# A change to a kernel

A Trainium2 kernel in raw Bass. Each change is traced through the code before it is run; then its result is given, and at the end why.

## The inputs

From the reference program:

~~~python
kernel_name = 'mk_adaln_d1_jaxref_r8_c516b9'
~~~

The reference program's inputs, by name, type and shape:

~~~text
L0_attn_x: float32 [2, 512, 256]
L0_attn_in_proj_w: float32 [1288, 256]
L0_attn_conv_w: float32 [768, 1, 4]
L0_attn_conv_b: float32 [768]
L0_attn_A_log: float32 [8]
L0_attn_D: float32 [8]
L0_attn_dt_bias: float32 [8]
L0_attn_norm_w: float32 [512]
L0_attn_out_proj_w: float32 [256, 512]
L0_ffn_Wg: float32 [256, 8]
L0_ffn_W1: float32 [8, 256, 352]
L0_ffn_W3: float32 [8, 256, 352]
L0_ffn_W2: float32 [8, 352, 256]
L0_ffn_sw1: float32 [256, 352]
L0_ffn_sw3: float32 [256, 352]
L0_ffn_sw2: float32 [352, 256]
L0_c: float32 [2, 256]
L0_wmod: float32 [256, 1536]
~~~

## The kernel

This version passes the check below. Parts that the changes do not touch are left out, as marked.

~~~python
from contextlib import ExitStack
import concourse.bass as bass
from concourse import mybir
P = 128
D = 256
KD = D // P
NB = 2
L = 512
NT = NB * L // P
TB = L // P
DI = 512
MD = DI // P
NH = 8
HD = DI // NH
NS = 128
Q = 64
NQ = P // Q
TAPS = 4
MC = MD + 2
DPROJ = 2 * DI + 2 * NS + NH
NE = 8
EB = 4
CAP = NB * L // NE
HID = 352
JH = 3
HJ = [0, P, HID - P]
DUP = HJ[1] + P - HJ[2]
EPS = 1e-5
C_CW = 0
C_CB = C_CW + MC * TAPS
C_NW = C_CB + MC
C_D = C_NW + MD
C_AL = C_D + MD
C_DB = C_AL + NH
C_C = C_DB + NH
C_WG = C_C + KD * NB
NPACK = C_WG + KD * NE
SA, CA, GA, SB, CB, GB = range(6)
def build(nc, x, in_w, out_w, pack, wmod, w1, w3, w2, sw1, sw3, sw2, out):
    f32, f32r, bf16, i32 = mybir.dt.float32, mybir.dt.float32r, mybir.dt.bfloat16, mybir.dt.int32
    ALU, ACT, AX = mybir.AluOpType, mybir.ActivationFunctionType, mybir.AxisListType
    mod_rows = nc.dram_tensor("mod_rows", (NB, 4, D), f32, kind="Internal").ap()
    xd = nc.dram_tensor("xd", (NE * CAP + NB * L, D), f32, kind="Internal").ap()
    oe = nc.dram_tensor("oe", (NE * CAP, D), f32, kind="Internal").ap()
    with ExitStack() as ctx:
        def sb(name, shape, dt=f32):
            return ctx.enter_context(nc.sbuf_tensor(name, shape, dt))
        def sem(name):
            return ctx.enter_context(nc.semaphore(name))
        ident = sb("ident", [P, P])
# ... lines 51 to 56 left out
        ones_b = sb("ones_b", [P, P], bf16)
        neg_half = sb("neg_half", [P, NH])
        euler = sb("euler", [P, NT * NH])
        rank = sb("rank", [P, TB, NE])
        slot0 = sb("slot0", [P, TB, NE])
        spill = sb("spill", [P, NT])
        zero = sb("zero", [P, D])
        pk = sb("pk", [P, NPACK])
        xs = sb("xs", [P, NT, D])
        wm = sb("wm", [P, KD, 6 * D])
        shw1 = sb("shw1", [P, KD, HID])
        shw3 = sb("shw3", [P, KD, HID])
        shw2 = sb("shw2", [P, JH, D])
        ew1 = sb("ew1", [P, EB, KD, HID])
        ew3 = sb("ew3", [P, EB, KD, HID])
        ew2 = sb("ew2", [P, EB, JH, D])
        sc = sb("sc", [P, KD * NB])
        mcol = sb("mcol", [P, 2 * NB * KD])
        mrow = sb("mrow", [P, NB, 4, D])
        shw2g = sb("shw2g", [P, NB, JH, D])
        stats = sb("stats", [P, NT, 6])
        stats2 = sb("stats2", [P, 6])
        mv = sb("mv", [P, NT, 2])
        ve = sb("ve", [P, NT])
        rstd = sb("rstd", [P, NT])
        mv2 = sb("mv2", [P, NT, 2])
        ve2 = sb("ve2", [P, NT])
        rstd2 = sb("rstd2", [P, NT])
        xn = sb("xn", [P, NT, D])
        h2 = xn
        cent = sb("cent", [P, D])
        hT = sb("hT", [P, KD, NB * L])
        acc = sb("acc", [P, 3, L])
        xcT = sb("xcT", [P, MC, NB * L])
        zs = sb("zs", [P, MD, NB * L])
        NDT = NT * NH
# ... lines 93 to 117 left out
        cnts = sb("cnts", [P, NT, NE])
        cnt = sb("cnt", [P, NT])
        keep = sb("keep", [P, NT])
        flat = sb("flat", [P, NT])
        dlt = sb("dlt", [P, NT])
        dest = sb("dest", [P, NT], i32)
        src = sb("src", [P, NT], i32)
        ex = sb("ex", [P, NT, NE])
        es = sb("es", [P, NT])
        gate = sb("gate", [P, NT])
        sg = acc
        shact = wm_flat.rearrange("p (j n) -> p j n", j=JH)
        eact = sb("eact", [P, 2, HID])
        xg = zs[:, 0:2, :].rearrange("p m (e d) -> p (m e) d", d=D)
        oes = zs[:, 2:4, :].rearrange("p m (e d) -> p (m e) d", d=D)
        gath = xcT[:, 0:2, :].rearrange("p m (t d) -> p (m t) d", d=D)
        res = xcT[:, 2:4, :].rearrange("p m (t d) -> p (m t) d", d=D)
        with ExitStack() as mixer:
            def sb_mixer(name, shape):
                return mixer.enter_context(nc.sbuf_tensor(name, shape, f32))
            win = sb_mixer("win", [P, KD, DPROJ])
# ... lines 139 to 160 left out
        bank = [ctx.enter_context(nc.psum_tensor(f"bank{i}", [P, 512], f32))[:, :] for i in range(8)]
        SEG, ST, X, BG, YD, YOFF, YT, MISC = range(8)
# ... lines 163 to 171 left out
        g_ps = bank[BG][:, P:P + Q]
        h2T_ps = bank[BG][:, P + Q:P + Q + D]
        up_bank = [(0, 1), (5, 6)]
        down_bank = [3, 4]
        xdT_ps = bank[MISC][:, 0:KD * P]
        actT_ps = bank[X][:, 0:JH * P]
        sd_bank = [0, 1, 5, 6]
        s_pack, s_x = sem("pack_in"), [sem(f"x{t}_in") for t in range(NT)]
        s_wma, s_wmb = sem("wmod_a_in"), sem("wmod_b_in")
        s_winx, s_winz = sem("winx_in"), sem("winz_in")
        s_wo, s_shw, s_sh2 = sem("wo_in"), sem("shared_up_in"), sem("shared_down_in")
        s_ewu = [sem(f"expert{e}_up_in") for e in range(NE)]
        s_ewd = [sem(f"expert{e}_down_in") for e in range(NE)]
        s_rowout, s_rowin = sem("mod_rows_out"), sem("mod_rows_in")
        s_zeroed, s_scat, s_xg = sem("xd_zeroed"), sem("scattered"), [sem(f"slots{q}_in") for q in range(NE // 2)]
        s_oeout, s_gath, s_out = sem("expert_out"), [sem(f"gathered{t}") for t in range(NT)], sem("stored")
# ... lines 188 to 193 left out
        s_sq, s_h2T = sem("y_squared"), sem("h2T")
# ... lines 195 to 199 left out
        s_ve, s_xn, s_mcol, s_conv = sem("variance"), sem("x_normed"), sem("mod_cols"), sem("conv_done")
        s_nabs, s_dt, s_wog = sem("neg_abs"), sem("time_steps"), sem("wo_gated")
        s_m, s_xdt, s_gm = sem("m_matrix"), sem("x_dt"), sem("g_masked")
        s_yoffe, s_y, s_st = sem("yoff_scaled"), sem("y_sum"), sem("states")
        s_sqs, s_cent = sem("squares_summed"), sem("x_centred")
        s_ydx, s_rv, s_x1, s_ve2, s_h2 = sem("y_plus_dx"), sem("mean_square"), sem("x1"), sem("variance2"), sem("h2_rows")
        s_sh, s_oh, s_dest, s_gate = sem("logits_shifted"), sem("one_hot"), sem("slots"), sem("gates")
        s_pre = sem("shared_added")
        s_act, s_oes, s_fin = sem("up_act"), sem("expert_rows"), sem("final_rows")
        p_mc, p_mt, p_hT, p_dt, p_proj = sem("p_mod_cols"), sem("p_mod_rows"), sem("p_hT"), sem("p_dt"), sem("p_proj")
        p_small, p_xtok, p_bg, p_seg = sem("p_small"), sem("p_x_tokens"), sem("p_b_g"), sem("p_seg")
        p_yd, p_yoff, p_st, p_yT, p_ssq, p_out = sem("p_y_diag"), sem("p_y_off"), sem("p_state"), sem("p_yT"), sem("p_sum_squares"), sem("p_out")
        p_h2T, p_lg, p_pos = sem("p_h2T"), sem("p_logits"), sem("p_positions")
        p_actT = sem("p_act_T")
        p_up, p_xdT, p_dn, p_sd = sem("p_up"), sem("p_slots_T"), sem("p_down"), sem("p_shared_down")
        block = ctx.enter_context(nc.Block())
        def tok(c):
            return slice(c * P, (c + 1) * P)
        def seq(b):
            return slice(b * L, (b + 1) * L)
        def decays_before(c, q):
            return NQ * c + q + 1 - (c // TB + 1)
        PROJ = [0, 1, MC, 2, 3, MC + 1, 4, 5, MC + 2, MC + 3]
        NPROJ = MC + MD
        def place(b, q):
            return b * NPROJ + PROJ.index(q)
        UPS = [("shared", b, j) for b in range(NB) for j in range(JH)] + [("expert", e, 0) for e in range(NE)]
        NSH = NB * JH
        @block.sync
        def _(sp):
# ... lines 230 to 234 left out
            for t in range(TB):
                sp.dma_start(xs[:, t, :], xv[:, t, :]).then_inc(s_x[t], 16)
            sp.dma_start(win[:, :, DI:DPROJ], wiv[:, :, DI:DPROJ]).then_inc(s_winx, 16)
            for t in range(TB, NT):
                sp.dma_start(xs[:, t, :], xv[:, t, :]).then_inc(s_x[t], 16)
            sp.dma_start(wm[:, :, 2 * D:6 * D], wmv[:, :, 2 * D:6 * D]).then_inc(s_wmb, 16)
            sp.dma_start(win[:, :, 0:DI], wiv[:, :, 0:DI]).then_inc(s_winz, 16)
# ... lines 242 to 246 left out
            sp.wait_ge(s_rowout, 16)
            sp.dma_start(mrow[:, :, :, :].rearrange("p b a d -> p (b a d)"),
                         mod_rows.rearrange("b q d -> (b q d)").partition_broadcast(P)).then_inc(s_rowin, 16)
            sp.dma_start(shw2[:, 0:2, :], sw2[0:2 * P, :].rearrange("(j p) n -> p j n", p=P)).then_inc(s_sh2, 16)
            sp.dma_start(shw2[DUP:P, 2, :], sw2[2 * P:HID, :]).then_inc(s_sh2, 16)
            sp.wait_ge(s_const, 1)
            for e in range(NE):
                sp.dma_start(xd[e * CAP:(e + 1) * CAP, :], zero[:, :]).then_inc(s_zeroed, 16)
            sp.wait_ge(s_pad, 1)
            def load_up(e):
                q = e % EB
                if e >= EB:
                    sp.wait_ge(s_wr, 2 * (e - EB + 1))
                sp.dma_start(ew1[:, q, :, :], w1[e].rearrange("(k p) n -> p k n", p=P)).then_inc(s_ewu[e], 16)
                sp.dma_start(ew3[:, q, :, :], w3[e].rearrange("(k p) n -> p k n", p=P)).then_inc(s_ewu[e], 16)
            def load_down(e):
                q = e % EB
                if e >= EB:
                    sp.wait_ge(s_w2, e - EB + 1)
                sp.dma_start(ew2[:, q, 0:2, :], w2[e, 0:2 * P, :].rearrange("(j p) n -> p j n", p=P)).then_inc(s_ewd[e], 16)
                sp.dma_start(ew2[DUP:P, q, 2, :], w2[e, 2 * P:HID, :]).then_inc(s_ewd[e], 16)
            for e in range(EB):
                load_up(e)
                load_down(e)
            sp.wait_ge(s_scat, 16 * NT)
            for q in range(NE // 2):
                sp.dma_start(xg[:, 2 * q:2 * q + 2, :],
                             xd[2 * q * CAP:(2 * q + 2) * CAP, :].rearrange("(e p) d -> p e d", p=P)).then_inc(s_xg[q], 16)
            load_up(EB)
            load_up(EB + 1)
            load_down(EB)
            load_down(EB + 1)
            load_up(EB + 2)
            load_up(EB + 3)
            for e in range(NE):
                if e in (1, 2):
                    load_down(EB + e + 1)
                sp.wait_ge(s_oes, e + 1)
                sp.dma_start(oe[e * CAP:(e + 1) * CAP, :], oes[:, e, :]).then_inc(s_oeout, 16)
            ov = out.rearrange("b (t p) d -> (b t) p d", p=P)
            for t in range(NT):
                sp.wait_ge(s_fin, t + 1)
                sp.dma_start(ov[t], res[:, t, :]).then_inc(s_out, 16)
            sp.wait_ge(s_out, 16 * NT)
        @block.gpsimd
        def _(pool):
            chained = [0]
            def then_wait(ins):
                chained[0] += 1
                ins.then_inc(s_pc, 1)
                pool.wait_ge(s_pc, chained[0])
            pool.memset(zero[:, :], 0.0)
            pool.memset(neg_half[:, :], -0.5)
            pool.memset(euler[:, :], 2.718281828459045)
            pool.memset(ones_b[:, :], 1.0)
            pool.memset(ones[:, :], 1.0)
            pool.memset(half[:, :, :], 1.0)
            then_wait(pool.memset(ident[:, :], 0.0))
            pool.affine_select(out=ident[:, :], in_=ident[:, :], compare_op=ALU.not_equal, fill=1.0,
# ... lines 306 to 318 left out
            pool.affine_select(out=half[:, :, :], in_=half[:, :, :], compare_op=ALU.is_ge, fill=0.0, base=Q - 1,
                               pattern=[[Q, NQ], [0, P]], channel_multiplier=-1)
            then_wait(pool.affine_select(out=le2v, in_=le2v, compare_op=ALU.is_ge, fill=0.0, base=0,
                                         pattern=[[-Q, NQ], [0, Q]], channel_multiplier=1))
            pool.tensor_tensor(le[:, :], le2[:, 0:Q], le2[:, Q:P], ALU.add)
# ... lines 324 to 327 left out
            pool.iota(spill[:, :], pattern=[[P, NT]], base=NE * CAP, channel_multiplier=1,
                      allow_small_or_imprecise_dtypes=True).then_inc(s_const, 1)
            for b in range(NB):
                pool.wait_ge(s_ve, b + 1)
# ... lines 332 to 352 left out
            def masked_a(c):
                if c >= 2:
                    pool.wait_ge(p_seg, c - 1)
                pool.tensor_tensor(al[:, c % 2, :, :], le[:, :].unsqueeze(1).to_broadcast([P, NH, Q]),
                                   a[:, c, :].unsqueeze(2).to_broadcast([P, NH, Q]), ALU.mult).then_inc(s_al, 1)
            def rest_decay(c):
                pool.wait_ge(s_xdt, c + 1)
                pool.wait_ge(s_dec, c // TB + 1)
                if c >= 2:
                    pool.wait_ge(p_st, NQ * (c - 1))
                pool.tensor_tensor(xdd[:, c % 2, :].rearrange("p (h d) -> p h d", h=NH),
                                   xdt[:, c % 2, :].rearrange("p (h d) -> p h d", h=NH),
                                   dec[:, c // TB, 1, c % TB, :].unsqueeze(2).to_broadcast([P, NH, HD]),
                                   ALU.mult).then_inc(s_xdd, 1)
# ... lines 367 to 375 left out
            def gated(c):
                pool.wait_ge(s_ydx, c + 1)
                pool.wait_ge(s_zs, MD * (c // TB + 1))
                if c >= 2:
                    pool.wait_ge(p_out, c - 1)
                pool.tensor_tensor(yg[:, c % 2, :, :], ydx[:, c % 2, :, :], zs[:, :, tok(c)], ALU.mult).then_inc(s_yg, 1)
            pool.wait_ge(s_dt, 1)
            masked_a(0)
# ... lines 384 to 391 left out
            def rrms(c):
                pool.wait_ge(s_rv, c + 1)
                pool.tensor_tensor(rr[:, c:c + 1], rv[:, c:c + 1], neg_half[:, 0:1], ALU.pow).then_inc(s_rr, 1)
            def norm2(c):
                pool.wait_ge(s_ve2, c + 1)
                pool.tensor_tensor(rstd2[:, c:c + 1], ve2[:, c:c + 1], neg_half[:, 0:1], ALU.pow).then_inc(s_rstd2, 1)
            def scatter(b):
                pool.wait_ge(s_dest, b + 1)
                pool.wait_ge(s_zeroed, 16 * NE)
                for t in range(b * TB, (b + 1) * TB):
                    pool.indirect_dma_start(out=xd, out_offset=bass.IndirectOffsetOnAxis(ap=dest[:, t:t + 1], axis=0),
                                            in_=h2[:, t, :], in_offset=None).then_inc(s_scat, 16)
            rest_decay(0)
            rest_decay(1)
            for c in range(NT):
                decayed_state(c, 1)
                if c + 1 < NT:
                    if c == 0:
# ... lines 410 to 428 left out
            norm2(NT - 1)
            def down_weights_rest(e):
                pool.wait_ge(s_w2h, e + 1)
                pool.tensor_tensor(w2r[:, e % 2, :, :], ew2[:, e % EB, :, :], w2h[:, e % 2, :, :],
                                   ALU.subtract).then_inc(s_w2, 1)
            scatter(0)
            scatter(1)
            for e in range(NE):
                down_weights_rest(e)
            pool.wait_ge(s_oeout, 16 * NE)
            for t in range(NT):
                pool.indirect_dma_start(out=gath[:, t, :], out_offset=None, in_=oe,
                                        in_offset=bass.IndirectOffsetOnAxis(ap=src[:, t:t + 1], axis=0)).then_inc(s_gath[t], 16)
        @block.scalar
        def _(act):
            act.wait_ge(s_pack, 16)
            act.activation(sc[:, :], pk[:, C_C:C_C + KD * NB], ACT.Silu).then_inc(s_sc, 1)
            act.wait_ge(s_mcol, 1)
            def hT_out(b):
# ... lines 448 to 462 left out
            def conv_silu(i):
                b, m = divmod(i, MC)
                act.wait_ge(s_conv, i + 1)
                act.activation(xcT[:, m, seq(b)], acc[:, i % 3, :], ACT.Silu).then_inc(s_xc, 1)
            def z_silu(b, m):
                n = place(b, MC + m)
                act.wait_ge(p_proj, n + 1)
                act.activation(zs[:, m, seq(b)], bank[proj_bank[n % 4]], ACT.Silu).then_inc(s_zs, 1)
            hT_out(0)
            for b in range(NB):
# ... lines 473 to 490 left out
            def decays(b):
                act.wait_ge(p_small, b + 1)
                act.activation(dec[:, b, :, :, :].rearrange("p q t h -> p (q t h)"), small_ps, ACT.Exp).then_inc(s_dec, 1)
            def decay_matrix(c):
                act.wait_ge(p_seg, c + 1)
                if c >= 2:
                    act.wait_ge(p_yd, c - 1)
                act.activation(lm[:, c % 2, :, :].rearrange("p h l -> p (h l)"),
                               bank[SEG], ACT.Exp).then_inc(s_l, 1)
            def b_tokens(c):
                act.wait_ge(p_bg, c + 1)
                if c >= 2:
                    act.wait_ge(p_st, NQ * (c - 1))
                act.activation(btok[:, c % 2, :], b_ps, ACT.Copy).then_inc(s_btok, 1)
            def heads_scaled(out, ps, scale):
                for h in range(NH):
                    cols = slice(h * HD, (h + 1) * HD)
                    ins = act.activation(out[:, cols], ps[:, cols], ACT.Copy, scale=scale[:, h:h + 1])
                return ins
            def y_off(c):
                act.wait_ge(p_yoff, c + 1)
                if c >= 1:
                    act.wait_ge(s_y, c)
                heads_scaled(yoff, bank[YOFF], dec[:, c // TB, 0, c % TB, :]).then_inc(s_yoffe, 1)
            def y_squared(c):
                act.wait_ge(s_yg, c + 1)
                if c >= 2:
                    act.wait_ge(s_sqs, c - 1)
                act.activation(sq[:, c % 2, :, :].rearrange("p m n -> p (m n)"),
                               yg[:, c % 2, :, :].rearrange("p m n -> p (m n)"), ACT.Square).then_inc(s_sq, 1)
            def h2T_out(t):
                act.wait_ge(p_h2T, t + 1)
                act.activation(h2T[:, :, tok(t)], h2T_ps.rearrange("p (k n) -> p k n", k=KD), ACT.Copy).then_inc(s_h2T, 1)
            def up_silu(u):
                kind, e, j = UPS[u]
                act.wait_ge(p_up, u + 1)
                if u >= 2:
                    act.wait_ge(s_act, u - 1)
                n = L if kind == "shared" else HID
                act.activation(sg[:, u % 2, 0:n], bank[up_bank[u % 2][0]][:, 0:n], ACT.Silu).then_inc(s_sg, 1)
            def up_weights_high(e):
# ... lines 532 to 536 left out
                for high, w in ((w1h, ew1), (w3h, ew3)):
                    act.activation(high[:, e % 2, :, :].rearrange("p k n -> p (k n)"),
                                   w[:, e % EB, :, :].rearrange("p k n -> p (k n)"), ACT.Copy).then_inc(s_wh, 1)
            def down_weights_high(e):
                act.wait_ge(s_ewd[e], 32)
# ... lines 542 to 544 left out
                act.activation(w2h[:, e % 2, :, :].rearrange("p j n -> p (j n)"),
                               ew2[:, e % EB, :, :].rearrange("p j n -> p (j n)"), ACT.Copy).then_inc(s_w2h, 1)
            def slots_high(e):
                act.wait_ge(p_xdT, e + 1)
                if e >= 2:
                    act.wait_ge(p_up, NSH + e - 1)
                act.activation(xdh[:, e % 2, :, :].rearrange("p k n -> p (k n)"), xdT_ps, ACT.Copy).then_inc(s_xdh, 1)
            def act_high(e):
                act.wait_ge(p_actT, e + 1)
                if e >= 2:
                    act.wait_ge(p_dn, e - 1)
                act.activation(acth[:, e % 2, :, :].rearrange("p j n -> p (j n)"), actT_ps, ACT.Copy).then_inc(s_ah, 1)
# ... lines 557 to 597 left out
        def _(dve):
            vec = nc.vector
            chained = [0]
            def then_wait(ins):
                chained[0] += 1
                ins.then_inc(s_vc, 1)
                dve.wait_ge(s_vc, chained[0])
# ... lines 605 to 664 left out
            def gated_out_weights(b):
                dve.wait_ge(s_rowin, 16)
                dve.wait_ge(s_wo, 16)
                for m in range(MD):
                    vec.scalar_tensor_tensor(wog[:, b, m, :], wo[:, m, :], pk[:, C_NW + m:C_NW + m + 1],
                                             mrow[:, b, 0, :], ALU.mult, ALU.mult).then_inc(s_wog, 1)
            def x_dt(c):
                dve.wait_ge(p_xtok, c + 1)
                if c >= 2:
                    dve.wait_ge(p_yd, c - 1)
                    dve.wait_ge(s_xdd, c - 1)
                vec.tensor_tensor(xdt[:, c % 2, :].rearrange("p (h d) -> p h d", h=NH),
                                  bank[X].rearrange("p (h d) -> p h d", h=NH),
                                  dt[:, c, :].unsqueeze(2).to_broadcast([P, NH, HD]), ALU.mult).then_inc(s_xdt, 1)
            def g_masked(c):
                dve.wait_ge(s_btok, c + 1)
                vec.tensor_tensor(gm[:, c % 2, :], g_ps, le[:, :], ALU.mult).then_inc(s_gm, 1)
            def m_matrix(c):
                dve.wait_ge(s_l, c + 1)
                dve.wait_ge(s_gm, c + 1)
                vec.tensor_tensor(lm[:, c % 2, :, :], lm[:, c % 2, :, :],
                                  gm[:, c % 2, :].unsqueeze(1).to_broadcast([P, NH, Q]), ALU.mult).then_inc(s_m, 1)
            def y_sum(c):
                dve.wait_ge(s_yoffe, c + 1)
                dve.wait_ge(p_yd, c + 1)
                if c >= 2:
                    dve.wait_ge(p_yT, c - 1)
                vec.tensor_tensor(y[:, c % 2, :], yoff, bank[YD], ALU.add).then_inc(s_y, 1)
            def state(c, q):
                dve.wait_ge(p_st, NQ * c + q + 1)
# ... lines 695 to 699 left out
                dve.wait_ge(s_sdec, decays_before(c, q))
                vec.tensor_tensor(st[:, c % 2, q, :], stdec[:, q, :], bank[ST], ALU.add).then_inc(s_st, 1)
            def y_plus_dx(c):
                dve.wait_ge(p_yT, c + 1)
# ... lines 704 to 709 left out
            def squares_summed(t):
# ... lines 711 to 713 left out
                vec.tensor_reduce(sqs[:, t % 2, :], sq[:, t % 2, :, :].rearrange("p m n -> p n m"),
                                  AX.X, ALU.add).then_inc(s_sqs, 1)
            def mean_square(t):
                dve.wait_ge(p_ssq, t + 1)
                vec.tensor_scalar(rv[:, t:t + 1], ssq_ps[:, t:t + 1], 1.0 / DI, EPS, ALU.mult, ALU.add).then_inc(s_rv, 1)
            def x1_stats(t):
                dve.wait_ge(s_rr, t + 1)
                vec.scalar_tensor_tensor(xs[:, t, :], out_ps, rr[:, t:t + 1], xs[:, t, :],
                                         ALU.mult, ALU.add).then_inc(s_x1, 1)
                dve.wait_ge(s_x1, t + 1)
                then_wait(vec.bn_stats(stats2[:, :], xs[:, t, :]))
                then_wait(vec.bn_aggr(mv2[:, t, :], stats2[:, :]))
                vec.tensor_scalar(ve2[:, t:t + 1], mv2[:, t, 1:2], EPS, None, ALU.add).then_inc(s_ve2, 1)
                vec.scalar_tensor_tensor(cent[:, :], xs[:, t, :], mv2[:, t, 0:1], mrow[:, t // TB, CB - GA, :],
                                         ALU.subtract, ALU.mult).then_inc(s_cent, 1)
            def h2_rows(t):
                dve.wait_ge(s_cent, t + 1)
                dve.wait_ge(s_rstd2, t + 1)
                vec.scalar_tensor_tensor(h2[:, t, :], cent[:, :], rstd2[:, t:t + 1], mrow[:, t // TB, SB - GA, :],
                                         ALU.mult, ALU.add).then_inc(s_h2, 1)
            def route(b):
                ts, n = slice(b * TB, (b + 1) * TB), [P, TB, NE]
                lg = lg_ps.rearrange("p (t e) -> p t e", e=NE)[:, ts, :]
                dve.wait_ge(p_lg, (b + 1) * TB)
                if b == 0:
                    dve.wait_ge(s_h2T, TB + 1)
                then_wait(vec.tensor_reduce(mx[:, ts], lg, AX.X, ALU.max))
                ins = vec.tensor_tensor(sh[:, ts, :], lg, mx[:, ts].unsqueeze(2).to_broadcast(n), ALU.subtract)
                ins.then_inc(s_sh, 1)
                dve.wait_ge(s_sh, b + 1)
                then_wait(vec.scalar_tensor_tensor(cand[:, ts, :], sh[:, ts, :], 0.0, rank[:, :, :], ALU.is_ge, ALU.mult))
                then_wait(vec.tensor_reduce(best[:, ts], cand[:, ts, :], AX.X, ALU.max))
                then_wait(vec.tensor_tensor(oh[:, ts, :], cand[:, ts, :], best[:, ts].unsqueeze(2).to_broadcast(n), ALU.is_equal))
                for t in range(b * TB, (b + 1) * TB):
                    if t == 0:
# ... lines 749 to 751 left out
                    if t % TB < TB - 1:
                        then_wait(ins)
                ins.then_inc(s_oh, 1)
                then_wait(vec.tensor_tensor(offs[:, ts, :], oh[:, ts, :], slot0[:, :, :], ALU.mult))
                then_wait(vec.tensor_reduce(off[:, ts], offs[:, ts, :], AX.X, ALU.add))
            def slots(b):
                ts = slice(b * TB, (b + 1) * TB)
                dve.wait_ge(p_pos, b + 1)
                then_wait(vec.tensor_tensor(cnts[:, ts, :], pos_ps.rearrange("p (t e) -> p t e", e=NE)[:, ts, :],
                                            oh[:, ts, :], ALU.mult))
                then_wait(vec.tensor_reduce(cnt[:, ts], cnts[:, ts, :], AX.X, ALU.add))
                vec.tensor_scalar(keep[:, ts], cnt[:, ts], float(CAP), None, ALU.is_le)
                then_wait(vec.tensor_tensor(flat[:, ts], cnt[:, ts], off[:, ts], ALU.add))
                then_wait(vec.tensor_tensor(dlt[:, ts], flat[:, ts], spill[:, ts], ALU.subtract))
                then_wait(vec.tensor_tensor(dlt[:, ts], dlt[:, ts], keep[:, ts], ALU.mult))
                vec.tensor_tensor(src[:, ts], flat[:, ts], keep[:, ts], ALU.mult)
                vec.tensor_tensor(dest[:, ts], dlt[:, ts], spill[:, ts], ALU.add).then_inc(s_dest, 1)
            dve.wait_ge(s_const, 1)
            x_dt(0)
            g_masked(0)
            x_dt(1)
            g_masked(1)
# ... lines 774 to 794 left out
            def up_act(u):
                kind, e, j = UPS[u]
                dve.wait_ge(s_sg, u + 1)
                g, w = bank[up_bank[u % 2][1]], sg[:, u % 2, :]
                if kind == "shared":
                    vec.tensor_tensor(shact[:, j, seq(e)], w, g, ALU.mult).then_inc(s_act, 1)
                else:
                    if e >= 2:
                        dve.wait_ge(p_actT, e - 1)
                    vec.tensor_tensor(eact[:, e % 2, :], w[:, 0:HID], g[:, 0:HID], ALU.mult).then_inc(s_act, 1)
            squares_summed(NT - 2)
            y_plus_dx(NT - 1)
# ... lines 807 to 819 left out
            def up_weights_rest(e):
                for i, (rest, high, w) in enumerate(((w1r, w1h, ew1), (w3r, w3h, ew3))):
                    dve.wait_ge(s_wh, 2 * e + i + 1)
                    vec.tensor_tensor(rest[:, e % 2, :, :], w[:, e % EB, :, :], high[:, e % 2, :, :],
                                      ALU.subtract).then_inc(s_wr, 1)
            def slots_rest(e):
                dve.wait_ge(s_xdh, e + 1)
                vec.tensor_tensor(xdr[:, e % 2, :, :].rearrange("p k n -> p (k n)"), xdT_ps,
                                  xdh[:, e % 2, :, :].rearrange("p k n -> p (k n)"), ALU.subtract).then_inc(s_xdr, 1)
            def act_rest(e):
                dve.wait_ge(s_ah, e + 1)
                vec.tensor_tensor(actr[:, e % 2, :, :].rearrange("p j n -> p (j n)"), actT_ps,
                                  acth[:, e % 2, :, :].rearrange("p j n -> p (j n)"), ALU.subtract).then_inc(s_ar, 1)
            def expert_rows(e):
                dve.wait_ge(p_dn, e + 1)
                vec.tensor_copy(oes[:, e, :], bank[down_bank[e % 2]][:, 0:D]).then_inc(s_oes, 1)
            for u in range(2, NSH):
                up_act(u)
                if u < 4:
                    up_weights_rest(u - 2)
            slots_rest(0)
            for e in range(NE):
                if e + 1 < NE:
                    slots_rest(e + 1)
                up_act(NSH + e)
                if e >= 1:
                    act_rest(e - 1)
                if e >= 2:
                    expert_rows(e - 2)
                if e + 2 < NE:
                    up_weights_rest(e + 2)
            act_rest(NE - 1)
            expert_rows(NE - 2)
            expert_rows(NE - 1)
            def shared_added(t):
                dve.wait_ge(p_sd, t + 1)
                vec.tensor_tensor(res[:, t, :], xs[:, t, :], bank[sd_bank[t % 4]][:, 0:D], ALU.add).then_inc(s_pre, 1)
            for t in range(2):
                shared_added(t)
            dve.wait_ge(s_ex, 1)
            then_wait(vec.tensor_reduce(es[:, :], ex[:, :, :], AX.X, ALU.add))
            then_wait(vec.reciprocal(gate[:, :], es[:, :]))
            then_wait(vec.tensor_tensor(gate[:, :], gate[:, :], keep[:, :], ALU.mult))
            shared_added(2)
            for t in range(NT):
                dve.wait_ge(s_gath[t], 16)
                then_wait(vec.scalar_tensor_tensor(gath[:, t, :], gath[:, t, :], gate[:, t:t + 1],
                                                   mrow[:, t // TB, GB - GA, :], ALU.mult, ALU.mult))
                dve.wait_ge(s_pre, t + 1)
                vec.tensor_tensor(res[:, t, :], res[:, t, :], gath[:, t, :], ALU.add).then_inc(s_fin, 1)
                if t + 3 < NT:
                    shared_added(t + 3)
        @block.tensor
        def _(pe):
            mm = pe.matmul
            pe.wait_ge(s_sc, 1)
            def transposed_x(b):
                for i in range(TB):
# ... lines 878 to 931 left out
            def small(b):
                if b == 0:
                    pe.wait_ge(s_dt, 1)
                    pe.wait_ge(s_mraw, 2)
                else:
                    pe.wait_ge(s_ydx, TB - 2)
                n = TB * NH
                rhs = a[:, b * TB:(b + 1) * TB, :].rearrange("p t h -> p (t h)")
                for q, lhs in enumerate((le2[:, :], gt2[:, :], half[:, 0, :], half[:, 1, :])):
                    ins = mm(small_ps[:, q * n:(q + 1) * n], lhs, rhs, start=True, stop=True)
                ins.then_inc(p_small, 1)
            def prep(c):
# ... lines 944 to 955 left out
                if c >= 5:
                    pe.wait_ge(s_h2T, c - 4)
                pe.transpose(b_ps, xcT[:, MD, tok(c)], ident[:, :])
                for q in range(NQ):
# ... lines 960 to 965 left out
                mm(bank[SEG], gt2[:, :], al[:, c % 2, :, :].rearrange("p h l -> p (h l)"),
                   start=True, stop=True).then_inc(p_seg, 1)
            def state_sum(c, q):
                pe.wait_ge(s_btok, c + 1)
# ... lines 970 to 972 left out
                rows = slice(q * Q, (q + 1) * Q)
                mm(bank[ST], btok[rows, c % 2, :], xdd[rows, c % 2, :], start=True, stop=True).then_inc(p_st, 1)
            def off_diagonal(c):
                if c == 0:
# ... lines 977 to 1014 left out
            def sum_squares(c):
                pe.wait_ge(s_sqs, c + 1)
                if c >= 1:
                    pe.wait_ge(s_x1, c)
                mm(ssq_ps[:, c:c + 1], sqs[:, c % 2, :], ones[:, 0:1], start=True, stop=True).then_inc(p_ssq, 1)
            def h2_transposed(t):
                pe.wait_ge(s_h2, t + 1)
                pe.wait_ge(s_gm, min(t + 5, NT))
                if t >= 1:
                    pe.wait_ge(s_h2T, t)
                if t > TB:
                    pe.wait_ge(s_sh, 1)
                for k in range(KD):
                    ins = pe.transpose(h2T_ps[:, k * P:(k + 1) * P], h2[:, t, k * P:(k + 1) * P], ident[:, :])
                ins.then_inc(p_h2T, 1)
            def logits(t):
                pe.wait_ge(s_h2T, t + 1)
                pe.wait_ge(s_gm, min(t + 6, NT))
                if t >= TB:
                    pe.wait_ge(s_sh, 1)
                for k in range(KD):
                    ins = mm(lg_ps[:, t * NE:(t + 1) * NE], h2T[:, k, tok(t)], pk[:, C_WG + k * NE:C_WG + (k + 1) * NE],
                             start=(k == 0), stop=(k == KD - 1))
                ins.then_inc(p_lg, 1)
            def positions(b):
                pe.wait_ge(s_oh, b + 1)
                pe.wait_ge(s_y, NT)
                if b == 1:
                    pe.wait_ge(s_dest, 1)
                n = TB * NE
                ps = pos_ps[:, b * n:(b + 1) * n]
                ts = slice(b * TB, (b + 1) * TB)
                mm(ps, le_b[:, :], oh[:, ts, :].rearrange("p t e -> p (t e)"), start=True, stop=False)
                mm(ps, ones_b[:, :], pre[:, ts, :].rearrange("p t e -> p (t e)"), start=False, stop=True).then_inc(p_pos, 1)
            def up_shared(u, q):
                _, b, j = UPS[u]
                if q == 0:
                    if u == 0:
                        pe.wait_ge(s_shw, 32)
                        pe.wait_ge(s_l, NT)
                        pe.wait_ge(s_st, NQ * NT)
                    if u == 1:
                        pe.wait_ge(s_yoffe, NT)
                        pe.wait_ge(s_ydx, NT)
                    if u >= 2:
                        pe.wait_ge(s_act, u - 1)
                    pe.wait_ge(s_h2T, TB * (b + 1))
                w = (shw1, shw3)[q]
                for k in range(KD):
                    ins = mm(bank[up_bank[u % 2][q]], w[:, k, HJ[j]:HJ[j] + P], h2T[:, k, seq(b)],
                             start=(k == 0), stop=(k == KD - 1))
                if q:
                    ins.then_inc(p_up, 1)
            def slots_transposed(e):
                pe.wait_ge(s_xg[e // 2], 16)
                if e >= 1:
                    pe.wait_ge(s_xdr, e)
                for k in range(KD):
                    ins = pe.transpose(xdT_ps[:, k * P:(k + 1) * P], xg[:, e, k * P:(k + 1) * P], ident[:, :])
                ins.then_inc(p_xdT, 1)
            def up_expert(e, q):
                u, r = NSH + e, e % 2
                if q == 0:
                    pe.wait_ge(s_xdr, e + 1)
                    pe.wait_ge(s_act, u - 1)
                pe.wait_ge(s_wr, 2 * e + q + 1)
                high, rest = ((w1h, w1r), (w3h, w3r))[q]
                ps = bank[up_bank[u % 2][q]][:, 0:HID]
                for k in range(KD):
                    mm(ps, xdh[:, r, k, :], high[:, r, k, :], start=(k == 0), stop=False)
                    mm(ps, xdh[:, r, k, :], rest[:, r, k, :], start=False, stop=False)
                    ins = mm(ps, xdr[:, r, k, :], high[:, r, k, :], start=False, stop=(k == KD - 1))
                if q:
                    ins.then_inc(p_up, 1)
            def act_transposed(e):
                pe.wait_ge(s_act, NSH + e + 1)
                if e >= 1:
                    pe.wait_ge(s_ar, e)
                for j in range(JH):
                    ins = pe.transpose(actT_ps[:, j * P:(j + 1) * P], eact[:, e % 2, HJ[j]:HJ[j] + P], ident[:, :])
                ins.then_inc(p_actT, 1)
            def down_expert(e):
                r = e % 2
                pe.wait_ge(s_ar, e + 1)
                pe.wait_ge(s_w2, e + 1)
                if e >= 2:
                    pe.wait_ge(s_oes, e - 1)
                ps = bank[down_bank[e % 2]][:, 0:D]
                for j in range(JH):
                    mm(ps, acth[:, r, j, :], w2h[:, r, j, :], start=(j == 0), stop=False)
                    mm(ps, acth[:, r, j, :], w2r[:, r, j, :], start=False, stop=False)
                    ins = mm(ps, actr[:, r, j, :], w2h[:, r, j, :], start=False, stop=(j == JH - 1))
                ins.then_inc(p_dn, 1)
            def down_shared(t):
                pe.wait_ge(s_shg, NB)
                pe.wait_ge(s_act, len(UPS))
                if t >= 4:
                    pe.wait_ge(s_pre, t - 3)
                for j in range(JH):
                    ins = mm(bank[sd_bank[t % 4]][:, 0:D], shact[:, j, tok(t)], shw2g[:, t // TB, j, :],
                             start=(j == 0), stop=(j == JH - 1))
                ins.then_inc(p_sd, 1)
            small(0)
            project(NB - 1, PROJ[-1])
            prep(0)
            prep(1)
# ... lines 1121 to 1153 left out
            up_shared(1, 1)
            logits(NT - 2)
            h2_transposed(NT - 1)
            up_shared(2, 0)
            logits(NT - 1)
            up_shared(2, 1)
            up_shared(3, 0)
            positions(1)
            up_shared(3, 1)
            for u in range(4, NSH):
                for q in range(2):
                    up_shared(u, q)
            slots_transposed(0)
            for e in range(NE):
                up_expert(e, 0)
                if e + 1 < NE:
                    slots_transposed(e + 1)
                up_expert(e, 1)
                if e >= 1:
                    act_transposed(e - 1)
                if e >= 2:
                    down_expert(e - 2)
            act_transposed(NE - 1)
            down_expert(NE - 2)
            down_shared(0)
            down_expert(NE - 1)
            for t in range(1, NT):
                down_shared(t)
def kernel(L0_attn_x, L0_attn_in_proj_w, L0_attn_conv_w, L0_attn_conv_b, L0_attn_A_log, L0_attn_D,
           L0_attn_dt_bias, L0_attn_norm_w, L0_attn_out_proj_w, L0_ffn_Wg, L0_ffn_W1, L0_ffn_W3,
           L0_ffn_W2, L0_ffn_sw1, L0_ffn_sw3, L0_ffn_sw2, L0_c, L0_wmod):
    import numpy as np
    import concourse.bacc as bacc
    from concourse.bass_utils import run_bass_kernel_spmd
    def blocks(m):
        m = np.asarray(m)
        m = m.reshape(-1, P, int(np.prod(m.shape[1:])) if m.ndim > 1 else 1)
        return m.transpose(1, 0, 2).reshape(P, -1)
    pack = np.concatenate([
        blocks(L0_attn_conv_w), blocks(L0_attn_conv_b), blocks(L0_attn_norm_w),
        blocks(np.repeat(np.asarray(L0_attn_D), HD)),
        np.broadcast_to(np.asarray(L0_attn_A_log), (P, NH)), np.broadcast_to(np.asarray(L0_attn_dt_bias), (P, NH)),
        blocks(np.asarray(L0_c).T), blocks(L0_ffn_Wg)], axis=1)
    ins = {
        "x": L0_attn_x, "in_w": np.asarray(L0_attn_in_proj_w).T, "out_w": np.asarray(L0_attn_out_proj_w).T,
        "pack": pack, "wmod": L0_wmod, "w1": L0_ffn_W1, "w3": L0_ffn_W3, "w2": L0_ffn_W2,
        "sw1": L0_ffn_sw1, "sw3": L0_ffn_sw3, "sw2": L0_ffn_sw2,
    }
    nc = bacc.Bacc("TRN2", target_bir_lowering=False, num_devices=1)
    arrays, aps = {}, {}
    for name, value in ins.items():
        value = np.ascontiguousarray(value)
        arrays[f"in_{name}"] = value
        aps[name] = nc.dram_tensor(f"in_{name}", value.shape, mybir.dt.from_np(value.dtype), kind="ExternalInput").ap()
    aps["out"] = nc.dram_tensor("out_x", (NB, L, D), mybir.dt.float32, kind="ExternalOutput").ap()
    build(nc, **aps)
    return run_bass_kernel_spmd(nc, [arrays], core_ids=[0]).results[0]["out_x"]
~~~

## The check

Each version is built for the chip and then run in the instruction-level simulator with its race detector on. The run must end, and the outputs must be finite and agree with the reference within bounds. A version can fail by a data race, a semaphore race, a deadlock, NaN or inf, wrong values, a read of memory that it has not written, or a refusal by the build. The simulator fills memory that was never written with NaN and refuses most reads of bytes that still belong to an earlier tile.

## Change 1, to the kernel above

~~~diff
--- before.py
+++ after.py
@@ -40,8 +40,8 @@
     f32, f32r, bf16, i32 = mybir.dt.float32, mybir.dt.float32r, mybir.dt.bfloat16, mybir.dt.int32
     ALU, ACT, AX = mybir.AluOpType, mybir.ActivationFunctionType, mybir.AxisListType
     mod_rows = nc.dram_tensor("mod_rows", (NB, 4, D), f32, kind="Internal").ap()
-    xd = nc.dram_tensor("xd", (NE * CAP + NB * L, D), f32, kind="Internal").ap()
-    oe = nc.dram_tensor("oe", (NE * CAP, D), f32, kind="Internal").ap()
+    xd = nc.dram_tensor("xd", (NE * CAP + NB * L, D + 1), f32, kind="Internal").ap()
+    oe = nc.dram_tensor("oe", (NB * L + NE * CAP, D), f32, kind="Internal").ap()
     with ExitStack() as ctx:
         def sb(name, shape, dt=f32):
             return ctx.enter_context(nc.sbuf_tensor(name, shape, dt))
@@ -82,7 +82,8 @@
         mv2 = sb("mv2", [P, NT, 2])
         ve2 = sb("ve2", [P, NT])
         rstd2 = sb("rstd2", [P, NT])
-        xn = sb("xn", [P, NT, D])
+        xn_id = sb("xn_id", [P, NT, D + 1])
+        xn = xn_id[:, :, 0:D]
         h2 = xn
         cent = sb("cent", [P, D])
         hT = sb("hT", [P, KD, NB * L])
@@ -121,15 +122,16 @@
         flat = sb("flat", [P, NT])
         dlt = sb("dlt", [P, NT])
         dest = sb("dest", [P, NT], i32)
-        src = sb("src", [P, NT], i32)
+        slot_tok = sb("slot_tok", [P, NE], i32)
         ex = sb("ex", [P, NT, NE])
         es = sb("es", [P, NT])
         gate = sb("gate", [P, NT])
         sg = acc
         shact = wm_flat.rearrange("p (j n) -> p j n", j=JH)
         eact = sb("eact", [P, 2, HID])
-        xg = zs[:, 0:2, :].rearrange("p m (e d) -> p (m e) d", d=D)
-        oes = zs[:, 2:4, :].rearrange("p m (e d) -> p (m e) d", d=D)
+        xg_id = zs[:, :, :].rearrange("p m n -> p (m n)")[:, 0:NE * (D + 1)].rearrange("p (e d) -> p e d", e=NE)
+        xg = xg_id[:, :, 0:D]
+        oes = xcT[:, 4:6, :].rearrange("p m (e d) -> p (m e) d", d=D)
         gath = xcT[:, 0:2, :].rearrange("p m (t d) -> p (m t) d", d=D)
         res = xcT[:, 2:4, :].rearrange("p m (t d) -> p (m t) d", d=D)
         with ExitStack() as mixer:
@@ -175,7 +177,8 @@
         down_bank = [3, 4]
         xdT_ps = bank[MISC][:, 0:KD * P]
         actT_ps = bank[X][:, 0:JH * P]
-        sd_bank = [0, 1, 5, 6]
+        EARLY = 2
+        sd_bank = [3, 4, 0, 1, 5, 6, 0, 1]
         s_pack, s_x = sem("pack_in"), [sem(f"x{t}_in") for t in range(NT)]
         s_wma, s_wmb = sem("wmod_a_in"), sem("wmod_b_in")
         s_winx, s_winz = sem("winx_in"), sem("winz_in")
@@ -203,8 +206,8 @@
         s_yoffe, s_y, s_st = sem("yoff_scaled"), sem("y_sum"), sem("states")
         s_sqs, s_cent = sem("squares_summed"), sem("x_centred")
         s_ydx, s_rv, s_x1, s_ve2, s_h2 = sem("y_plus_dx"), sem("mean_square"), sem("x1"), sem("variance2"), sem("h2_rows")
-        s_sh, s_oh, s_dest, s_gate = sem("logits_shifted"), sem("one_hot"), sem("slots"), sem("gates")
-        s_pre = sem("shared_added")
+        s_sh, s_oh, s_dest = sem("logits_shifted"), sem("one_hot"), sem("slots")
+        s_pre, s_gated = sem("shared_added"), sem("rows_gated")
         s_act, s_oes, s_fin = sem("up_act"), sem("expert_rows"), sem("final_rows")
         p_mc, p_mt, p_hT, p_dt, p_proj = sem("p_mod_cols"), sem("p_mod_rows"), sem("p_hT"), sem("p_dt"), sem("p_proj")
         p_small, p_xtok, p_bg, p_seg = sem("p_small"), sem("p_x_tokens"), sem("p_b_g"), sem("p_seg")
@@ -251,7 +254,10 @@
             sp.dma_start(shw2[DUP:P, 2, :], sw2[2 * P:HID, :]).then_inc(s_sh2, 16)
             sp.wait_ge(s_const, 1)
             for e in range(NE):
-                sp.dma_start(xd[e * CAP:(e + 1) * CAP, :], zero[:, :]).then_inc(s_zeroed, 16)
+                sp.dma_start(xd[e * CAP:(e + 1) * CAP, 0:D], zero[:, :]).then_inc(s_zeroed, 16)
+            sp.dma_start(xd[0:NE * CAP, D:D + 1].rearrange("(e p) o -> p (e o)", p=P), spill[:, :]).then_inc(s_zeroed, 16)
+            for t in range(NT):
+                sp.dma_start(oe[t * P:(t + 1) * P, :], zero[:, :]).then_inc(s_zeroed, 16)
             sp.wait_ge(s_pad, 1)
             def load_up(e):
                 q = e % EB
@@ -270,7 +276,7 @@
                 load_down(e)
             sp.wait_ge(s_scat, 16 * NT)
             for q in range(NE // 2):
-                sp.dma_start(xg[:, 2 * q:2 * q + 2, :],
+                sp.dma_start(xg_id[:, 2 * q:2 * q + 2, :],
                              xd[2 * q * CAP:(2 * q + 2) * CAP, :].rearrange("(e p) d -> p e d", p=P)).then_inc(s_xg[q], 16)
             load_up(EB)
             load_up(EB + 1)
@@ -278,11 +284,11 @@
             load_down(EB + 1)
             load_up(EB + 2)
             load_up(EB + 3)
-            for e in range(NE):
-                if e in (1, 2):
-                    load_down(EB + e + 1)
-                sp.wait_ge(s_oes, e + 1)
-                sp.dma_start(oe[e * CAP:(e + 1) * CAP, :], oes[:, e, :]).then_inc(s_oeout, 16)
+            load_down(EB + 2)
+            load_down(EB + 3)
+            sp.wait_ge(s_oeout, 16 * NE)
+            for t in range(NT):
+                sp.dma_start(gath[:, t, :], oe[t * P:(t + 1) * P, :]).then_inc(s_gath[t], 16)
             ov = out.rearrange("b (t p) d -> (b t) p d", p=P)
             for t in range(NT):
                 sp.wait_ge(s_fin, t + 1)
@@ -296,6 +302,8 @@
                 ins.then_inc(s_pc, 1)
                 pool.wait_ge(s_pc, chained[0])
             pool.memset(zero[:, :], 0.0)
+            pool.iota(xn_id[:, :, D], pattern=[[P, NT]], base=0, channel_multiplier=1,
+                      allow_small_or_imprecise_dtypes=True)
             pool.memset(neg_half[:, :], -0.5)
             pool.memset(euler[:, :], 2.718281828459045)
             pool.memset(ones_b[:, :], 1.0)
@@ -397,10 +405,10 @@
                 pool.tensor_tensor(rstd2[:, c:c + 1], ve2[:, c:c + 1], neg_half[:, 0:1], ALU.pow).then_inc(s_rstd2, 1)
             def scatter(b):
                 pool.wait_ge(s_dest, b + 1)
-                pool.wait_ge(s_zeroed, 16 * NE)
+                pool.wait_ge(s_zeroed, 16 * (NE + NT + 1))
                 for t in range(b * TB, (b + 1) * TB):
                     pool.indirect_dma_start(out=xd, out_offset=bass.IndirectOffsetOnAxis(ap=dest[:, t:t + 1], axis=0),
-                                            in_=h2[:, t, :], in_offset=None).then_inc(s_scat, 16)
+                                            in_=xn_id[:, t, :], in_offset=None).then_inc(s_scat, 16)
             rest_decay(0)
             rest_decay(1)
             for c in range(NT):
@@ -433,12 +441,14 @@
                                    ALU.subtract).then_inc(s_w2, 1)
             scatter(0)
             scatter(1)
+            down_weights_rest(0)
+            down_weights_rest(1)
             for e in range(NE):
-                down_weights_rest(e)
-            pool.wait_ge(s_oeout, 16 * NE)
-            for t in range(NT):
-                pool.indirect_dma_start(out=gath[:, t, :], out_offset=None, in_=oe,
-                                        in_offset=bass.IndirectOffsetOnAxis(ap=src[:, t:t + 1], axis=0)).then_inc(s_gath[t], 16)
+                if e + 2 < NE:
+                    down_weights_rest(e + 2)
+                pool.wait_ge(s_oes, e + 1)
+                pool.indirect_dma_start(out=oe, out_offset=bass.IndirectOffsetOnAxis(ap=slot_tok[:, e:e + 1], axis=0),
+                                        in_=oes[:, e, :], in_offset=None).then_inc(s_oeout, 16)
         @block.scalar
         def _(act):
             act.wait_ge(s_pack, 16)
@@ -764,7 +774,6 @@
                 then_wait(vec.tensor_tensor(flat[:, ts], cnt[:, ts], off[:, ts], ALU.add))
                 then_wait(vec.tensor_tensor(dlt[:, ts], flat[:, ts], spill[:, ts], ALU.subtract))
                 then_wait(vec.tensor_tensor(dlt[:, ts], dlt[:, ts], keep[:, ts], ALU.mult))
-                vec.tensor_tensor(src[:, ts], flat[:, ts], keep[:, ts], ALU.mult)
                 vec.tensor_tensor(dest[:, ts], dlt[:, ts], spill[:, ts], ALU.add).then_inc(s_dest, 1)
             dve.wait_ge(s_const, 1)
             x_dt(0)
@@ -833,10 +842,15 @@
             def expert_rows(e):
                 dve.wait_ge(p_dn, e + 1)
                 vec.tensor_copy(oes[:, e, :], bank[down_bank[e % 2]][:, 0:D]).then_inc(s_oes, 1)
+            def shared_added(t):
+                dve.wait_ge(p_sd, t + 1)
+                vec.tensor_tensor(res[:, t, :], xs[:, t, :], bank[sd_bank[t]][:, 0:D], ALU.add).then_inc(s_pre, 1)
             for u in range(2, NSH):
                 up_act(u)
                 if u < 4:
                     up_weights_rest(u - 2)
+            for t in range(EARLY):
+                shared_added(t)
             slots_rest(0)
             for e in range(NE):
                 if e + 1 < NE:
@@ -844,6 +858,10 @@
                 up_act(NSH + e)
                 if e >= 1:
                     act_rest(e - 1)
+                if e == 1:
+                    for q in range(NE // 2):
+                        dve.wait_ge(s_xg[q], 16)
+                    vec.tensor_copy(slot_tok[:, :], xg_id[:, :, D])
                 if e >= 2:
                     expert_rows(e - 2)
                 if e + 2 < NE:
@@ -851,24 +869,25 @@
             act_rest(NE - 1)
             expert_rows(NE - 2)
             expert_rows(NE - 1)
-            def shared_added(t):
-                dve.wait_ge(p_sd, t + 1)
-                vec.tensor_tensor(res[:, t, :], xs[:, t, :], bank[sd_bank[t % 4]][:, 0:D], ALU.add).then_inc(s_pre, 1)
-            for t in range(2):
-                shared_added(t)
             dve.wait_ge(s_ex, 1)
             then_wait(vec.tensor_reduce(es[:, :], ex[:, :, :], AX.X, ALU.add))
             then_wait(vec.reciprocal(gate[:, :], es[:, :]))
             then_wait(vec.tensor_tensor(gate[:, :], gate[:, :], keep[:, :], ALU.mult))
-            shared_added(2)
+            for t in range(EARLY, NT - 2):
+                shared_added(t)
+            def gated_rows(t):
+                dve.wait_ge(s_gath[t], 16)
+                vec.scalar_tensor_tensor(gath[:, t, :], gath[:, t, :], gate[:, t:t + 1],
+                                         mrow[:, t // TB, GB - GA, :], ALU.mult, ALU.mult).then_inc(s_gated, 1)
+            gated_rows(0)
             for t in range(NT):
-                dve.wait_ge(s_gath[t], 16)
-                then_wait(vec.scalar_tensor_tensor(gath[:, t, :], gath[:, t, :], gate[:, t:t + 1],
-                                                   mrow[:, t // TB, GB - GA, :], ALU.mult, ALU.mult))
+                if t + 1 < NT:
+                    gated_rows(t + 1)
+                dve.wait_ge(s_gated, t + 1)
                 dve.wait_ge(s_pre, t + 1)
                 vec.tensor_tensor(res[:, t, :], res[:, t, :], gath[:, t, :], ALU.add).then_inc(s_fin, 1)
-                if t + 3 < NT:
-                    shared_added(t + 3)
+                if t < 2:
+                    shared_added(NT - 2 + t)
         @block.tensor
         def _(pe):
             mm = pe.matmul
@@ -1097,7 +1116,9 @@
                 r = e % 2
                 pe.wait_ge(s_ar, e + 1)
                 pe.wait_ge(s_w2, e + 1)
-                if e >= 2:
+                if e < EARLY:
+                    pe.wait_ge(s_pre, e + 1)
+                else:
                     pe.wait_ge(s_oes, e - 1)
                 ps = bank[down_bank[e % 2]][:, 0:D]
                 for j in range(JH):
@@ -1107,11 +1128,17 @@
                 ins.then_inc(p_dn, 1)
             def down_shared(t):
                 pe.wait_ge(s_shg, NB)
-                pe.wait_ge(s_act, len(UPS))
-                if t >= 4:
+                if t < EARLY:
+                    pe.wait_ge(s_h2T, NT)
+                    pe.wait_ge(s_sh, NB)
+                    pe.wait_ge(s_dest, NB)
+                    pe.wait_ge(s_act, JH)
+                else:
+                    pe.wait_ge(s_act, len(UPS))
+                if t >= EARLY + 4:
                     pe.wait_ge(s_pre, t - 3)
                 for j in range(JH):
-                    ins = mm(bank[sd_bank[t % 4]][:, 0:D], shact[:, j, tok(t)], shw2g[:, t // TB, j, :],
+                    ins = mm(bank[sd_bank[t]][:, 0:D], shact[:, j, tok(t)], shw2g[:, t // TB, j, :],
                              start=(j == 0), stop=(j == JH - 1))
                 ins.then_inc(p_sd, 1)
             small(0)
@@ -1157,12 +1184,14 @@
             up_shared(2, 0)
             logits(NT - 1)
             up_shared(2, 1)
+            positions(1)
             up_shared(3, 0)
-            positions(1)
             up_shared(3, 1)
             for u in range(4, NSH):
                 for q in range(2):
                     up_shared(u, q)
+            for t in range(EARLY):
+                down_shared(t)
             slots_transposed(0)
             for e in range(NE):
                 up_expert(e, 0)
@@ -1175,9 +1204,8 @@
                     down_expert(e - 2)
             act_transposed(NE - 1)
             down_expert(NE - 2)
-            down_shared(0)
             down_expert(NE - 1)
-            for t in range(1, NT):
+            for t in range(EARLY, NT):
                 down_shared(t)
 def kernel(L0_attn_x, L0_attn_in_proj_w, L0_attn_conv_w, L0_attn_conv_b, L0_attn_A_log, L0_attn_D,
            L0_attn_dt_bias, L0_attn_norm_w, L0_attn_out_proj_w, L0_ffn_Wg, L0_ffn_W1, L0_ffn_W3,
~~~

### Trace

1. The hunks, in order.
 - DRAM: `xd` becomes 2048 rows by 257; `oe` becomes 2048 by 256.
 - SBUF: `xn_id` [P,8,257], with `xn` as its first 256 columns.
 - SBUF: `slot_tok` replaces `src`; `xg_id` views `zs` over 2056 floats; `oes` moves to `xcT[:, 4:6, :]`.
 - PSUM: `sd_bank = [3, 4, 0, 1, 5, 6, 0, 1]`, `EARLY = 2`.
 - Semaphores: `s_gate` goes, `s_gated` comes.
 - SP: one id-column store, eight `oe` zero stores, `xg_id` loads, `load_down(6)` and `load_down(7)` without interleaved stores, plain `gath` loads.
 - Pool: an id iota, a wait of 16*17, 257-wide scatters, then a scatter of `oes` into `oe` in place of the gathers.
 - DVE: `src` removed, early `shared_added`, the `slot_tok` copy, pipelined `gated_rows`.
 - PE: new waits in `down_expert` and `down_shared`, `positions(1)` one place earlier, two early `down_shared`.

2. Ids. `CAP` is 2*512/8 = 128, so `NE * CAP` is 1024. The iota over `xn_id[:, :, D]` gives 128*t+p, the token's row in `oe`. `spill` is 1024+128*t+p, and the column store puts 1024+128*e+p in slot row 128*e+p. An empty slot therefore scatters to its own row, 1024 to 2047, inside the 2048 rows of `oe`. Ids are at most 2047, exact in fp32, and the copy to `slot_tok` casts them to i32. Indices are unique within a DMA and across DMAs.

3. A token dropped by capacity has no slot. Its `oe` row keeps the zero from `sp.dma_start(oe[t * P:(t + 1) * P, :], zero[:, :])`, and its gate is multiplied by `keep` = 0. Finite and zero: the old result.

4. First writers of `xd`. Rows 0 to 1023 get columns 0:256 from `zero` and column 256 from `spill`. Is `spill` complete? Its iota carries `.then_inc(s_const, 1)` and SP waits `s_const` 1 before all these stores. The store's view `"(e p) o -> p (e o)"` has shape [128,8], as `spill`. Its runs are 4 bytes, 1024 in all: slow, but the Trainium skill's limit of 65,535 descriptors per DMA engine is far away.

5. Zero count: 8 + 1 + 8 = 17 stores at 16 each, 272. `pool.wait_ge(s_zeroed, 16 * (NE + NT + 1))` is 272, the full sum, so no partial completion can satisfy it. The later `oe` scatters sit behind it on pool, so zeroing precedes them. `s_scat` ends at 128 and SP waits 128; `s_oeout` receives 8*16 = 128 from pool and SP waits 128.

6. Does the scatter read column 256 of `xn_id` before its iota lands? `then_wait(pool.memset(ident...))` follows that iota on pool and waits for a later pool instruction; the Trainium skill gives per-core FIFO on GPSIMD, so each core has finished the iota. DVE writes through `xn` stop at column 255. `norm1` is left out; the name `xn` keeps the old shape.

7. `xg_id` covers floats 0 to 2055 of the 4096 in `zs`, reaching 8 floats into m=2. Does anyone still read them? `gated(c)` reads all of `zs`; its `s_yg` leads through the norm, `x1_stats`, `h2_rows`, logits and `route` to `s_dest` 2, which precedes `s_scat` 128. `oes` no longer lies in `zs`. Closed.

8. `oes` in `xcT` m=4,5 (B and C), shape [P,8,256]. The visible reader is `pe.transpose(b_ps, xcT[:, MD, tok(c)]...)`; `expert_rows(0)` waits `p_dn` 1, a matmul long after all chunk work, and PE finishes matmuls in order. `gath` is m 0:2 and `res` m 2:4, disjoint. Early `res[:, 0:2]` writes wait `p_sd`, also after PE's chunk work; DVE's own `y_plus_dx` reads are covered by `s_ydx` NT, which PE waits in `up_shared(1, 0)` before `p_sd`.

9. `slot_tok`: written at e=1 after all four `s_xg`, which SP issues without intermediate waits. `expert_rows(0)` runs at e=2 and increments `s_oes`. Pool waits `s_oes` 1 before its first use of the indices. DVE is strict FIFO, so the copy is done by then.

10. Early `down_shared(0)` and `(1)` write banks 3 (BG) and 4 (YD). Old readers: `h2T_ps` closes with `s_h2T` 8; `lg` with `s_sh` 2, the subtract being the second and last read; positions with `s_dest` 2, whose first operation reads `pos_ps`; YD reads with `s_y` NT inside `positions`. `g_ps` and `b_ps` close by `s_gm` in `logits`. The placement of `lg_ps` and `pos_ps` is left out, but the waits cover both. `s_act` 3 covers u=0..2, batch 0, j=0..2: exactly tokens 0 and 1.

11. Bank handover. `down_expert(0)` waits `s_pre` 1 and `(1)` waits `s_pre` 2, the DVE reads of banks 3 and 4. From e=2, `s_oes` e-1. The late ones use 0,1,5,6 after `s_act` 14; t=6 waits `s_pre` 3 (t=2 read bank 0) and t=7 waits `s_pre` 4 (t=3 read bank 1). All 8 operations increment `s_pre` in t order.

12. Deadlock at the early block? DVE finishes `up_act(5)` before `shared_added(0)`; PE finishes `up_shared(5, 1)` before `down_shared(0)`. The latter needs `s_dest` 2, from `slots(1)`, located before the printed `range(2, NSH)` loop. `s_shg` 2 depends on `gated_shared_weights`, left out; no printed line places it after the early use.

13. `positions(1)` now precedes `up_shared(3, 0)`. It needs `s_oh` 2, from `route(1)`, which needs `p_lg` 8 (`logits(NT - 1)` is already issued) and at most `up_act(0)`, `up_act(1)`, whose `p_up` 1 and 2 are also earlier. No cycle.

14. Pool loop. Weights 0 and 1 first, then e=0: weights 2, wait `s_oes` 1; e=1: weights 3, wait `s_oes` 2; e=5: weights 7; e=7: wait `s_oes` 8. Can PE starve on `s_w2`? `down_expert(3)` needs `s_w2` 4, available after `s_oes` 1, while it already waits for `s_oes` 2. `down_expert(7)` needs weights 7, after `s_oes` 5, and waits for 6. No new dependency. SP: `load_down(6)` needs `s_w2` 3 and `load_down(7)` needs 4, after `s_oes` 1 from expert 0. All up loads precede them.

15. Tail. `gated_rows(0)`, then at t=0 `gated_rows(1)`, wait `s_gated` 1, `s_pre` 1, add, `shared_added(6)`; at t=1 `shared_added(7)`; at t=6 `s_pre` 7 is met; at t=7 `s_gated` 8 is met. The in-place `gath` write is waited for before its read. Each `gath` load has its own semaphore.

16. Growth is 32 bytes per partition for `xn_id`, and `slot_tok` equals `src`; too small to sum. No finding survives. The riskiest new access is the early write to banks 3 and 4, closed by `pe.wait_ge(s_dest, NB)`, `s_sh` and `s_h2T`, and handed on by `pe.wait_ge(s_pre, e + 1)`. A small residue is the 4-byte column store at the build. The forecast is a pass.

Verdict before the run: it passes the check (chance of passing: 82 in 100).

### Result

The version was refused by the build.

~~~text
ValueError: Your last dimension for xd ap.ap=[[257, 128], [32896, 8]] isn't contiguous! This results in O(n) DMAs for 1 element each. Fix or silence with `dma_start(..., allow_slow_non_contiguous=True)` or `with nc.allow_non_contiguous_dma(reason=...)`, which add [1, 1] padding
  line 1237, in kernel: build(nc, **aps)
  line 231, in build: @block.sync
  line 258, in _: sp.dma_start(xd[0:NE * CAP, D:D + 1].rearrange("(e p) o -> p (e o)", p=P), spill[:, :]).then_inc(s_zeroed, 16)
~~~

## Trying a fix

The message rejects the DRAM side of the store at line 258. Change 1 widened `xd` to 257 floats and stores only column 256, viewed as `(e p) o -> p (e o)`. Its pattern is 128 rows at step 257, then 8 blocks at step 32896, which is 128 * 257. The last step is not 1, so every element is a separate transfer. Step 4 took this for merely slow.

The repair tried here gives each empty slot a valid row of `oe` using contiguous stores. Storing whole 257-wide rows with the marker 2048 does so. The smaller of the loaded id and `spill` is the token for a filled slot, below 1024, and 1024+128*e+p for an empty one. One store fewer makes the count 16 * 16. The other printed new stores have contiguous last dimensions.

~~~diff
--- before.py
+++ after.py
@@ -61,5 +61,6 @@
         slot0 = sb("slot0", [P, TB, NE])
         spill = sb("spill", [P, NT])
-        zero = sb("zero", [P, D])
+        zero_id = sb("zero_id", [P, D + 1])
+        zero = zero_id[:, 0:D]
         pk = sb("pk", [P, NPACK])
         xs = sb("xs", [P, NT, D])
@@ -255,6 +256,5 @@
             sp.wait_ge(s_const, 1)
             for e in range(NE):
-                sp.dma_start(xd[e * CAP:(e + 1) * CAP, 0:D], zero[:, :]).then_inc(s_zeroed, 16)
-            sp.dma_start(xd[0:NE * CAP, D:D + 1].rearrange("(e p) o -> p (e o)", p=P), spill[:, :]).then_inc(s_zeroed, 16)
+                sp.dma_start(xd[e * CAP:(e + 1) * CAP, :], zero_id[:, :]).then_inc(s_zeroed, 16)
             for t in range(NT):
                 sp.dma_start(oe[t * P:(t + 1) * P, :], zero[:, :]).then_inc(s_zeroed, 16)
@@ -303,4 +303,5 @@
                 pool.wait_ge(s_pc, chained[0])
             pool.memset(zero[:, :], 0.0)
+            pool.memset(zero_id[:, D:D + 1], float(NE * CAP + NB * L))
             pool.iota(xn_id[:, :, D], pattern=[[P, NT]], base=0, channel_multiplier=1,
                       allow_small_or_imprecise_dtypes=True)
@@ -406,5 +407,5 @@
             def scatter(b):
                 pool.wait_ge(s_dest, b + 1)
-                pool.wait_ge(s_zeroed, 16 * (NE + NT + 1))
+                pool.wait_ge(s_zeroed, 16 * (NE + NT))
                 for t in range(b * TB, (b + 1) * TB):
                     pool.indirect_dma_start(out=xd, out_offset=bass.IndirectOffsetOnAxis(ap=dest[:, t:t + 1], axis=0),
@@ -862,5 +863,5 @@
                     for q in range(NE // 2):
                         dve.wait_ge(s_xg[q], 16)
-                    vec.tensor_copy(slot_tok[:, :], xg_id[:, :, D])
+                    vec.tensor_tensor(slot_tok[:, :], xg_id[:, :, D], spill[:, :], ALU.min)
                 if e >= 2:
                     expert_rows(e - 2)
~~~

All stores into `xd` now write contiguous rows of 257, and the sixteen zero stores sum to 256, the new wait. `spill` and the id view both have shape [128, 8], and the values stay exact in fp32. `zero_id` adds at most 32 bytes per partition. The new memset precedes `s_const` on the same queue. The remaining risk is a fault hidden behind the build refusal, most likely in the early bank use or left-out readers. Chance of passing: 79 in 100.

The patched version passed the check.

The pass confirms that whole-row stores, the marker and the count of 256 work together; none was tested alone, and the patched version was not run on a chip. It cures the fault for the check and keeps the change's parts other than the column store. It gives up ready-made ids for empty slots: DVE now takes the smaller value. An SBUF tile holding each slot's own id beside its zeros would also make the stored rows contiguous, at more space if it is a tile of its own, and whether that fits was not summed.

## Why change 1 failed

The rule is the builder's and comes from the message: in raw Bass, as here, `dma_start` takes a non-contiguous last dimension only with an explicit allowance. The Trainium skill's DMA page gives the reason, one descriptor per element, and advises a contiguous last dimension. Before the change, `xd[e * CAP:(e + 1) * CAP, :]` was stored as whole rows, so its last dimension had step 1.

On a chip. The build refuses this version, so no program exists and nothing reaches a chip.

The trace in hindsight. Step 4 went wrong. Its count of 4-byte runs was right, but it measured the pattern against a hardware limit on descriptors and assumed that a slow pattern is an accepted one. Step 16 named the column store "at the build" as a residue and left it unpursued. Step 10's "exactly tokens 0 and 1" is too narrow: `s_act` 3 covers all of batch 0, token tiles 0 to 3, which includes the two tiles that the early `down_shared` calls read, so the wait is enough all the same.

The code gave a warning: the other rearranged DRAM operands printed on the failing SP queue, such as `"(e p) d -> p e d"` and `"(j p) n -> p j n"`, end in a contiguous dimension, and the new store carried no allowance. The early writes to banks 3 and 4, which step 16 called the riskiest access, stayed as they were in the patched version, and it passed.

To carry over. When a change to a raw Bass kernel adds a DMA whose DRAM operand is sliced or rearranged, such as one column of a row written alone, work out the step of the last dimension after the rearrange; if it is more than 1 and no allowance such as `allow_slow_non_contiguous=True` is given, expect the build to refuse it, however small the descriptor count.
